# A change to a kernel

A Trainium2 kernel in raw Bass. Each change is traced through the code before it is run; then its result is given, and at the end why.

## The inputs

From the reference program:

~~~python
kernel_name = 'mk_hybrid_d1_jaxref_r8_8e816c'
~~~

The reference program's inputs, by name, type and shape:

~~~text
L0_attn_a_x: float32 [16, 256, 128]
L0_attn_a_Wq: float32 [128, 128]
L0_attn_a_bq: float32 [128]
L0_attn_a_Wk: float32 [128, 128]
L0_attn_a_bk: float32 [128]
L0_attn_a_Wv: float32 [128, 128]
L0_attn_a_bv: float32 [128]
L0_attn_a_Wo: float32 [128, 128]
L0_attn_a_bo: float32 [128]
L0_attn_a_W1: float32 [128, 512]
L0_attn_a_b1: float32 [512]
L0_attn_a_W2: float32 [512, 128]
L0_attn_a_b2: float32 [128]
L0_attn_a_g1: float32 [128]
L0_attn_a_beta1: float32 [128]
L0_attn_a_g2: float32 [128]
L0_attn_a_beta2: float32 [128]
L0_attn_b_Wq: float32 [128, 1024]
L0_attn_b_bq: float32 [1024]
L0_attn_b_Wk: float32 [128, 1024]
L0_attn_b_bk: float32 [1024]
L0_attn_b_Wv: float32 [128, 1024]
L0_attn_b_bv: float32 [1024]
L0_attn_b_Wo: float32 [1024, 128]
L0_attn_b_bo: float32 [128]
L0_ffn_Wqkv: float32 [384, 128]
L0_ffn_bqkv: float32 [384]
L0_ffn_Wo: float32 [128, 128]
L0_ffn_bo: float32 [128]
L0_ffn_g1: float32 [128]
L0_ffn_be1: float32 [128]
L0_ffn_g2: float32 [128]
L0_ffn_be2: float32 [128]
L0_ffn_Wg: float32 [8, 128]
L0_ffn_W1: float32 [8, 128, 512]
L0_ffn_b1: float32 [8, 512]
L0_ffn_W2: float32 [8, 512, 128]
L0_ffn_b2: float32 [8, 128]
~~~

## The kernel

This version passes the check below. Parts that the changes do not touch are left out, as marked.

~~~python
from contextlib import ExitStack
import numpy as np
import concourse.bass as bass
from concourse import mybir
F32 = mybir.dt.float32
I32 = mybir.dt.int32
U32 = mybir.dt.uint32
ALU = mybir.AluOpType
ACT = mybir.ActivationFunctionType
AX = mybir.AxisListType
P = 128
D = 128
S, B = 16, 256
T = S * B
NT = T // P
PAIRS = NT // 2
HA = 16
HM, DM = 4, 32
HB, DB = 16, 64
F = 512
FC = F // P
E = 8
# ... lines 23 to 34 stand in the diff
        body(i, i, lambda k: 0 <= i - k < n, lambda k, slots=unroll: (i - k) // slots)
    for i in range(first):
        peeled(i)
    if n > first:
        with eng.Fori(0, (n - first) // unroll) as j:
            for u in range(first, first + unroll):
                body(j * unroll + u, u, lambda k: True,
                     lambda k, slots=unroll: j * (unroll // slots) + (u - k) // slots)
    for i in range(n, n + depth - 1):
        peeled(i)
def after(eng, sem, count):
    if not (isinstance(count, int) and count <= 0):
        eng.wait_ge(sem, count)
def build(nc, A, out):
    ctx = ExitStack()
    with ctx:
        def sb(name, shape, dt=F32):
            return ctx.enter_context(nc.sbuf_tensor(name, shape, dt))
        def sem(name):
            return ctx.enter_context(nc.semaphore(name))
        bank = [ctx.enter_context(nc.psum_tensor(f"bank{b}", [P, 512], F32)) for b in range(4)]
        wide = ctx.enter_context(nc.psum_tensor("wide", [P, 2048], F32))
        bank += [wide[:, 512 * b:512 * (b + 1)] for b in range(4)]
        x1_dram = nc.dram_tensor("x1_dram", [T, D], F32)
        x2_dram = nc.dram_tensor("x2_dram", [T, D], F32)
# ... lines 60 to 66 stand in the diff
        minus1 = sb("minus1", [P, 1])
        hats = sb("hats", [P, 2, D])
        blk8 = sb("blk8", [P, P])
        far = sb("far", [P, 32])
        lower = sb("lower", [P, P])
# ... lines 72 to 80 stand in the diff
        token_f = sb("token_f", [P, NT])
        token = sb("token", [P, NT], U32)
# ... lines 83 to 93 left out
        bo = sb("bo", [P, D])
# ... lines 95 to 99 left out
        wg = sb("wg", [P, E])
        rf0 = sb("rf0", [P, D])
# ... lines 102 to 108 stand in the diff
        both_m = sb("both_m", [P, 3, 2, 6])
        mean = sb("mean", [P, 3, 2, 6])
        spread_m = sb("spread_m", [P, 3, 2, 6])
        rstd = sb("rstd", [P, 3, 6])
        shift = sb("shift", [P, 3, 2])
        z0 = sb("z0", [P, 3, 2, D])
        z1 = sb("z1", [P, 3, 2, D])
        zt = sb("zt", [P, 3, 2, 2 * P])
# ... lines 117 to 120 left out
        xout = sb("xout", [P, 3, 2, D])
# ... lines 122 to 127 left out
        hot = sb("hot", [P, 3, 2, E])
        gone = sb("gone", [P, 3, 2, E])
# ... lines 130 to 139 stand in the diff
        owner = sb("owner", [P, ET], I32)
        first_f = sb("first_f", [P, ET])
        first_row = sb("first_row", [P, ET], I32)
        dest = sb("dest", [P, 3, 1], U32)
        var_e = sb("var_e", [P, 3, 1])
        mv = sb("mv", [P, 3, 2])
        gram = sb("gram", [P, 3, P])
        m_sb = sb("m_sb", [P, 3, D])
        early = sb("early", [P, 6144])
        late = sb("late", [P, 6144])
        rows_f = sb("rows_f", [P, 2048])
        rows_e = sb("rows_e", [P, E * F])
        hid_f = sb("hid_f", [P, 2048])
        def parts(whole, *shapes):
            at, cut = 0, []
            for shape in shapes:
                size = int(np.prod(shape))
                part = whole[:, at:at + size]
                names = "abcdef"[:len(shape)]
                if len(shape) > 1:
                    part = part.rearrange(f"p ({' '.join(names)}) -> p {' '.join(names)}",
                                          **dict(zip(names[1:], shape[1:])))
                cut.append(part)
                at += size
            assert at <= whole.shape[1], at
            return cut
# ... lines 166 to 168 left out
        bias_b, fold_f = parts(late, (P,), (P,))
        wb_raw, wb_t = parts(early, (3, HB * DB), (3, HB // 2, D))
        bias_b2, row_f, row_a = parts(rows_f, (E * D,), (4 * D,), (3 * D,))
        bias_b1 = rows_e
        row_f, row_a, row_a2 = row_f[0:1], row_a[0:1], row_a2[0:1]
        k_r, exp_q, exp_k, kv, den, xres = parts(
# ... lines 175 to 184 stand in the diff
        const_step = sem("const_step")
        stats_init = sem("stats_init")
        programs = {"sync": [], "gpsimd": [], "scalar": [], "vector": [], "tensor": []}
        def on(engine):
            def add(f):
                programs[engine].append(f)
                return f
            return add
        @on("gpsimd")
        def _(pool):
            nc.gpsimd.memset(zero[:, :], 0.0).then_inc(const_step, 1)
            nc.gpsimd.memset(ones[:, :], 1.0).then_inc(const_step, 1)
            nc.gpsimd.memset(spread[:, :], ROW).then_inc(const_step, 1)
# ... lines 198 to 203 stand in the diff
                           allow_small_or_imprecise_dtypes=True).then_inc(const_step, 1)
            pool.wait_ge(const_step, 5)
            def select(out_, in_, pattern, base, mult, op, fill):
                return nc.gpsimd.affine_select(out=out_, in_=in_, compare_op=op, fill=fill, base=base,
                                               pattern=pattern, channel_multiplier=mult)
            select(ident[:, :], zero[:, 0:P], [[-1, P]], 0, 1, ALU.not_equal, 1.0).then_inc(const_step, 1)
            pool.wait_ge(const_step, 6)
            nc.gpsimd.tensor_scalar(centre[:, :], ident[:, :], 1.0, -1.0 / D, ALU.mult, ALU.add).then_inc(eyes_made, 1)
            select(lower[:, :], ones[:, :], [[1, P]], 0, -1, ALU.is_gt, 0.0).then_inc(const_step, 1)
            select(blk8[:, :], ones[:, :], [[-8, HA], [0, 8]], 0, 1, ALU.is_ge, 0.0).then_inc(const_step, 1)
            pool.wait_ge(const_step, 8)
# ... lines 215 to 223 stand in the diff
            select(rooms_row[:, :], rooms[:, :], [[0, E]], 0, -1, ALU.is_ge, 0.0).then_inc(const_step, 1)
            select(blk16, ones[:, :], [[-16, 8], [0, 16]], 0, 1, ALU.is_ge, 0.0).then_inc(const_step, 1)
            pool.wait_ge(const_step, 15)
            select(blk16, blk16, [[16, 8], [0, 16]], 15, -1, ALU.is_ge, 0.0).then_inc(const_step, 1)
            select(reached[:, :], ones[:, 0:7], [[-16, 7]], -16, 1, ALU.is_ge, 0.0).then_inc(const_step, 1)
            nc.gpsimd.iota(token_f[:, :], [[P // 16, NT]], base=0, channel_multiplier=B,
                           allow_small_or_imprecise_dtypes=True).then_inc(const_step, 1)
            pool.wait_ge(const_step, 18)
            nc.gpsimd.memset(z0[0:1, 0, 0, 0:1], 0.0).then_inc(consts_made, 1)
# ... lines 233 to 239 stand in the diff
            return v.rearrange("(n a) -> n a", a=1)
        X_PARTS = ((0, 2), (2, 8), (8, 16), (16, 24), (24, 32))
        x_in = [sem(f"x_in{n}") for n in range(len(X_PARTS))]
# ... lines 243 to 266 left out
        def _(sp):
            xs = a["x"].rearrange("s (h p) d -> p (s h) d", p=P)
            for n, (lo, hi) in enumerate(X_PARTS):
                sp.dma_start(xa[:, lo:hi, :], xs[:, lo:hi, :]).then_inc(x_in[n], 16)
                if n == 0:
                    for dst, src in loads_q:
                        sp.dma_start(dst, src).then_inc(w_q_in, 16)
# ... lines 274 to 284 stand in the diff
                act.dma_start(dst, src).then_inc(w_a_in, 16)
        rows_made = sem("rows_made")
        fold_step = sem("fold_step")
        folds_made = sem("folds_made")
        hat_done = sem("hat_done")
        hat_kept = sem("hat_kept")
# ... lines 291 to 296 stand in the diff
            nc.vector.tensor_scalar_add(row_a[0:1, 0:2 * D], row_a[0:1, 0:2 * D], 1.0).then_inc(rows_made, 1)
        def folds(dve):
            dve.wait_ge(w_a_in, 16 * len(loads_a))
            dve.wait_ge(consts_made, 1)
# ... lines 301 to 303 left out
            nc.vector.tensor_scalar(fold_f[:, :], centre[:, :], col[:, 2:3], col16[:, 3:4], ALU.mult,
                                    ALU.add).then_inc(folds_made, 1)
# ... lines 306 to 316 left out
        def hat(width, lhsT, rhs, bias, dst, **kw):
            return dict(width=width, parts=[(0, width, [(lhsT, rhs)] + ([(spread[:, :], bias)] if bias is not None else []))],
                        dst=dst, **kw)
# ... lines 320 to 324 left out
        turned = [dict(width=3 * D, turns=[(n * D, wf_raw[:, n, :], ident[:, :]) for n in range(3)], dst=wf_t[:, :]),
# ... lines 326 to 334 left out
        hats_f.append(dict(width=3 * HB // 2, turns=[(0, bias_b[0:24, :], ident[0:24, 0:24])], scale=ROW,
                           dst=cols_b[:, :, :].rearrange("p m c -> p (m c)")))
        hats_b = [dict(width=4 * P, dst=wb_t[:, m, c:c + 4, :], cols=cols_b[:, m, c:c + 4],
# ... lines 338 to 348 stand in the diff
                               parts=[(n * P, P, [(wb_t[lo:lo + DB, 2, h0 // 2 + n, :], wb_o[lo:lo + DB, h0 // 2 + n, :])])
                                      for n in range(4)]))
        N_F = N_A + len(hats_f)
        N_HATS = N_F + len(hats_b)
        hats_b1, hats_b2 = hats_b[:6], hats_b[6:]
# ... lines 354 to 367 left out
        def hat_copies(eng, jobs, first, of_vector=False):
            for n, job in enumerate(jobs, first):
# ... lines 370 to 374 left out
                dst = job["dst"]
# ... lines 376 to 387 left out
        def _(pe):
            pe.wait_ge(eyes_made, 1)
            pe.wait_ge(w_q_in, 16 * len(loads_q))
            pe.wait_ge(rows_made, 1)
            hat_products(pe, hats_a[:1], 0)
        @on("scalar")
        def _(act):
            hat_copies(act, hats_a[:1], 0)
# ... lines 396 to 399 left out
        def both(x, n):
            return x[:, bass.ds(n * 2, 2), :]
# ... lines 402 to 567 left out
                    bn([tile(xa, i * 2), tile(xa, i * 2 + 1)], c, 0, g["stats0"])
# ... lines 569 to 624 left out
        def _(pool):
            g = a_s
            def body(i, s, has, lap):
                c = s % 2
                if has(0) or has(6):
                    made = [(g["stats2"], i - 5)] * has(6) + [(g["stats0"], i + 1)] * has(0)
                    roots(pool, c, i, 0, 4, made, g["step"], g["rstd"])
                if has(3):
                    roots(pool, c, i - 3, 4, 6, [(g["stats1"], i - 2)], g["step1"], g["rstd1"])
                if has(5):
                    if isinstance(i, int) and i == 5:
                        pool.wait_ge(w_a_in, 16 * len(loads_a))
                    after(pool, g["x1"], i - 6)
                    nc.gpsimd.tensor_tensor(xres[:, (s - 5) % 2, :, :], both(xa, i - 5), b2a[:, :].unsqueeze(1).to_broadcast([P, 2, D]),
                                            ALU.add).then_inc(g["xres"], 1)
            pipeline(pool, PAIRS, A_DEPTH, 2, body, A_FIRST)
        @on("sync")
        def _(sp):
            g = a_s
            rows = x1_dram[:, :].rearrange("(h p s) d -> p h s d", p=P, s=S)
            def body(i, s, has, lap):
                if has(6):
                    sp.wait_ge(g["x1"], i - 5)
                    sp.dma_start(rows[:, :, bass.ds(i - 6, 1), :].rearrange("p h a d -> p h (a d)"),
                                 xout[:, s % 2, :, :]).then_inc(a_stored[s % 2], 16)
            pipeline(sp, PAIRS, A_DEPTH, 2, body, A_FIRST)
        HATS_FIRST = 10
        HATS_SOON = {1: (10, 12), 2: (12, 14), 3: (14, 16), 4: (16, 17)}
        assert len(hats_f) == HATS_SOON[4][1]
        @on("tensor")
        def _(pe):
            pe.wait_ge(w_o_in, 16 * len(loads_o))
            pe.wait_ge(a_s["tmp"], PAIRS - 1)
            pe.wait_ge(a_s["z1"], PAIRS)
            hat_products(pe, hats_f[:HATS_FIRST], N_A)
        @on("scalar")
        def _(act):
            hat_copies(act, hats_f[:HATS_FIRST], N_A)
        @on("vector")
        def _(dve):
            dve.wait_ge(w_o_in, 16 * len(loads_o))
            hat_copies(dve, hats_f[:HATS_FIRST], N_A, of_vector=True)
        def hats_between(n, i):
            lo, hi = HATS_SOON[i] if n == 0 and isinstance(i, int) and i in HATS_SOON else (0, 0)
# ... lines 669 to 674 left out
        sorted_ = [sem(f"m_sorted{k}") for k in range(3)]
        x_back = [sem(f"m_x{k}") for k in range(len(G_PARTS))]
        wb_in = sem("wb_in")
        totals, cleared = sem("m_totals"), sem("m_cleared")
        LAST = (PAIRS - 1) % 3
        M_BODIES = PAIRS + 4
        def clear_p(dve, hats):
            dve.wait_ge(hat_kept, hats)
            nc.vector.memset(p_t[:, :, :, :, :], 0.0).then_inc(p_cleared, 1)
# ... lines 684 to 689 stand in the diff
            TT, QK, VB, SB, WO, AV, GB, RB = (bank[k] for k in range(8))
            def laps(k):
                return 32 * n * len(range(k, PAIRS, 3))
            @on("sync")
            def _(sp):
                for sem_, count in stored_before:
                    sp.wait_ge(sem_, count)
                rows = src_dram[:, :].rearrange("(t p) d -> p t d", p=P)
                for k, (lo, hi) in enumerate(G_PARTS):
                    sp.dma_start(xa[:, lo:hi, :], rows[:, lo:hi, :]).then_inc(x_back[k], 16)
            @on("tensor")
            def _(pe):
                g = m_s
                def body(i, s, has, lap):
                    c1, c2, c3, c4 = ((s - k) % 3 for k in (1, 2, 3, 4))
# ... lines 705 to 781 left out
            def _(act):
                g = m_s
                def body(i, s, has, lap):
                    c1, c2, c3 = ((s - k) % 3 for k in (1, 2, 3))
# ... lines 786 to 789 left out
                    if has(1) or has(5):
                        act.wait_ge(g["turned"], ob + i)
                        lo, hi = (0 if has(1) else 1), (2 if has(5) else 1)
# ... lines 793 to 826 left out
            def _(dve):
                g = m_s
                def body(i, s, has, lap):
                    c, c1, c2, c3, c4 = ((s - k) % 3 for k in (0, 1, 2, 3, 4))
# ... lines 831 to 835 left out
                        bn([tile(xa, i * 2), tile(xa, i * 2 + 1)], c, 0, g["stats0"])
# ... lines 837 to 931 left out
            def _(pool):
                g = m_s
                def body(i, s, has, lap):
                    made = [(g["stats0"], o + i + 1)] * has(0) + [(g["stats1"], o + i - 3)] * has(4)
                    if has(0) or has(4):
                        roots(pool, s % 3, ob + i, 0, 4, made, g["step"], g["rstd"])
                    if has(0):
                        pool.wait_ge(g["rstd"], ob + i + 1)
                        nc.gpsimd.tensor_tensor(shift[:, s % 3, :], mean[:, s % 3, 0, 0:2], rstd[:, s % 3, 0:2],
# ... lines 941 to 946 stand in the diff
                    if has(6):
                        after(pool, sorted_[s % 3], lap(6) * 32 + laps(s % 3))
                        nc.gpsimd.tensor_tensor(pay[:, s % 3, :, D:2 * D], both(xa, i - 6),
                                                b2f[:, :].unsqueeze(1).to_broadcast([P, 2, D]), ALU.add).then_inc(g["pay_x"], 1)
                    if has(7):
                        c = (s - 7) % 3
                        for t in range(2):
                            nc.gpsimd.indirect_dma_start(
# ... lines 955 to 962 stand in the diff
            @on("vector")
            def _(dve):
                made = [n * R_STEPS]
                def link(instruction):
                    made[0] += 1
                    instruction.then_inc(r_step, 1)
                    dve.wait_ge(r_step, made[0])
                def over_j(x):
# ... lines 971 to 1014 stand in the diff
        loaded = [sem(f"e_loaded{k}") for k in range(ZS)]
        stored = [sem(f"e_stored{k}") for k in range(3)]
        def times(k, slots, n):
            return 16 * n * len(range(k, ET, slots))
        def experts(n, target):
            o = n * ET
            DEPTH, FIRST = 6, 12
# ... lines 1022 to 1024 left out
            def _(pool):
                g = e_s
                def body(i, s, has, lap):
                    if has(5):
                        pool.wait_ge(g["y"], o + i - 4)
                        pool.wait_ge(g["dest"], o + i - 4)
                    if has(3):
                        pool.wait_ge(g["var"], o + i - 2)
                        nc.gpsimd.tensor_tensor(rstd[:, s % 3, 0:1], var_e[:, s % 3, :], half_neg[:, 0:1],
                                                ALU.pow).then_inc(g["rstd"], 1)
                    if has(5):
# ... lines 1036 to 1048 stand in the diff
                    at = sp.value_load(first_row[0:1, bass.ds(i, 1)], min_val=0, max_val=E * ROOM)
                    sp.dma_start(zs[:, s % ZS, :], sorted_dram[n][bass.ds(at, P), :]).then_inc(loaded[s % ZS], 16)
                pipeline(sp, ET, 1, ZS, body, FIRST)
            @on("tensor")
            def _(pe):
                g = e_s
                def body(i, s, has, lap):
                    c, c1, c2 = s % 3, (s - 1) % 3, (s - 2) % 3
# ... lines 1057 to 1059 left out
                        nc.tensor.transpose(TB[:, 0:P], zs[:, s % ZS, 0:D], ident[:, :]).then_inc(g["turned"], 1)
# ... lines 1061 to 1086 left out
            def _(act):
                g = e_s
                def body(i, s, has, lap):
                    c, c1 = s % 3, (s - 1) % 3
                    if has(0):
                        act.wait_ge(g["turned"], o + i + 1)
                        nc.scalar.activation(zt[:, c, 0, 0:P], TB[:, 0:P], ACT.Copy, bias=HAT).then_inc(g["zt"], 1)
# ... lines 1094 to 1096 left out
                                             ACT.Relu).then_inc(g["relu_a"], 1)
                    if has(0):
                        after(act, g["hid_b"], o + i - 2)
# ... lines 1100 to 1106 stand in the diff
                g = e_s
                def body(i, s, has, lap):
                    c, c1 = s % 3, (s - 1) % 3
                    if has(0):
                        e = dve.value_load(owner[0:1, bass.ds(i, 1)], min_val=0, max_val=E - 1)
# ... lines 1112 to 1121 left out
                    if has(4):
                        dve.wait_ge(g["rstd"], o + i - 3)
                        nc.vector.scalar_tensor_tensor(out=tmp[:, c1, 0, :], in0=VB[c1][:, 0:P], scalar=mv[:, c1, 0:1],
                                                       in1=g2f[:, :], op0=ALU.subtract, op1=ALU.mult).then_inc(g["tmp"], 1)
# ... lines 1126 to 1128 left out
                    if has(4):
                        dve.wait_ge(g["tmp"], o + i - 3)
# ... lines 1131 to 1137 stand in the diff
                    if has(0):
# ... lines 1139 to 1153 stand in the diff
                for k in range(3):
                    sp.wait_ge(stored[k], times(k, 3, 1))
                rows = x2_dram[:, :].rearrange("(t p) d -> p t d", p=P)
                for k, (lo, hi) in enumerate(G_PARTS):
# ... lines 1158 to 1167 stand in the diff
                g = b_s
                def body(i, s, has, lap):
                    roots(pool, s % 3, i, 0, 2, [(g["stats0"], i + 1)], g["step"], g["rstd"])
                    pool.wait_ge(g["z0"], i + 1)
                    nc.gpsimd.tensor_tensor(z1[:, s % 3, :, :], z0[:, s % 3, :, :], hats[:, :, :], ALU.add).then_inc(g["z"], 1)
                pipeline(pool, PAIRS, 1, 3, body, FIRST)
                clear_k(pool, hat_kept, N_HATS)
# ... lines 1175 to 1205 stand in the diff
                        for t in range(2):
# ... lines 1207 to 1224 stand in the diff
                g = b_s
# ... lines 1226 to 1266 stand in the diff
                pipeline(dve, PAIRS, DEPTH, 3, body, FIRST)
                clear_p(dve, N_HATS)
            return [(b_stored[k], 16 * len(range(k, PAIRS, 3))) for k in range(3)]
        a_done = [(s_, 16 * (PAIRS // 2)) for s_ in a_stored]
# ... lines 1271 to 1283 stand in the diff
        def _(dve):
            hat_copies(dve, hats_b1, N_F, of_vector=True)
        experts(0, x2_dram[:, :])
        @on("tensor")
        def _(pe):
            hat_products(pe, hats_b2, N_F + len(hats_b1))
        @on("scalar")
        def _(act):
            hat_copies(act, hats_b2, N_F + len(hats_b1))
# ... lines 1293 to 1297 left out
        def _(sp):
            for k in range(3):
                sp.wait_ge(stored[k], times(k, 3, 2))
        block = ctx.enter_context(nc.Block())
        @block.sync
        def _(eng):
            for stage in programs["sync"]:
                stage(eng)
        @block.gpsimd
        def _(eng):
            for stage in programs["gpsimd"]:
                stage(eng)
        @block.scalar
        def _(eng):
            for stage in programs["scalar"]:
                stage(eng)
        @block.vector
        def _(eng):
            for stage in programs["vector"]:
                stage(eng)
        @block.tensor
        def _(eng):
            for stage in programs["tensor"]:
                stage(eng)
# ... lines 1322 to 1333 left out
~~~

## The check

Each version is built for the chip and then run in the instruction-level simulator with its race detector on. The run must end, and the outputs must be finite and agree with the reference within bounds. A version can fail by a data race, a semaphore race, a deadlock, NaN or inf, wrong values, a read of memory that it has not written, or a refusal by the build. The simulator fills memory that was never written with NaN and refuses most reads of bytes that still belong to an earlier tile. The race detector takes semaphore waits and drains, with what follows from them, as order. Queue order serves between TensorE's matmuls and transposes, except in the row-tile case below; on another engine it does not order a compute instruction's write after an earlier compute instruction's read, whatever the distance. It also counts as data races, when nothing orders them, two engines on one PSUM bank and 32-partition quadrant, reads included; two matmuls from different row tiles of one tiling mode into one bank and quadrant; and two Pool instructions in which different Q7 cores both read or both write the same 16 partitions, the cores being counted from each operand's start partition. A wait on an engine's compute instruction covers its earlier compute instructions. Most reads of SBUF or PSUM bytes last written under another tensor's name are refused, padding included.

## Change 1, to the kernel above

~~~diff
--- before.py
+++ after.py
@@ -23,12 +23,15 @@
 ET = (T + E * (P - 1)) // P
 EW = F + F + D
 ZS = 9
-ROOM = T + 2 * P
+ROOM = (ET + 2) * P
+DROP = 4
 PAY = 2 * D + 1
 HAT = 0.125
 ROW = 1.0 / (D * HAT)
 EPS = 1e-5
 FAR = -1e30
+NOWHERE = 1 << 20
+PAD_RUN = 4
 def pipeline(eng, n, depth, unroll, body, first):
     assert first >= depth - 1 and (n - first) % unroll == 0
     def peeled(i):
@@ -60,7 +63,7 @@
         x3_dram = nc.dram_tensor("x3_dram", [T, D], F32)
         sorted_dram = [nc.dram_tensor(f"sorted{n}_dram", [P + E * ROOM, PAY], F32) for n in range(2)]
         ident = sb("ident", [P, P])
-        zero = sb("zero", [P, PAY - D])
+        zero = sb("zero", [P, P])
         spread = sb("spread", [1, P])
         half_neg = sb("half_neg", [P, 8])
         minus_half = sb("minus_half", [P, 2, 6])
@@ -72,9 +75,10 @@
         ones = sb("ones", [P, P])
         rank_w = sb("rank_w", [P, E])
         upto = sb("upto", [P, E, E])
-        steps = sb("steps", [P, NT])
+        rooms_up = sb("rooms_up", [P, E])
         tile_no = sb("tile_no", [P, ET])
         rooms = sb("rooms", [P, E])
+        at_row = sb("at_row", [P, 1])
         rooms_row = sb("rooms_row", [P, E])
         reached = sb("reached", [P, 7])
         b_low = sb("b_low", [P, 1])
@@ -102,7 +106,7 @@
         we = sb("we", [P, E, EW])
         ident4 = ident[:, :].unsqueeze(1).to_broadcast([P, 4, P])
         wb_o = sb("wb_o", [P, HB // 2, D])
-        qk_t = sb("qk_t", [P, HB, D])
+        wk = sb("wk", [P, HB * DB])
         vo = sb("vo", [P, HB, D])
         xa = sb("xa", [P, NT, D])
         stats = sb("stats", [P, 3, 6, 6])
@@ -130,10 +134,11 @@
         place = sb("place", [P, 2, E])
         pos = sb("pos", [P, 3, 2], U32)
         room_end = sb("room_end", [P, E])
-        pad_at = sb("pad_at", [P, E], I32)
+        room_last = sb("room_last", [P, E])
         n_tiles = sb("n_tiles", [P, E])
         ends = sb("ends", [P, E])
-        skip = sb("skip", [P, E])
+        tile_off = sb("tile_off", [P, E])
+        drop = sb("drop", [P, DROP + ET])
         beyond = sb("beyond", [P, ET])
         tile_of = sb("tile_of", [P, ET])
         owner_f = sb("owner_f", [P, ET])
@@ -175,10 +180,11 @@
             early[:, 0:HALF], (2, 2, P), (2, 2 * P), (2, 2, P), (2, 2, P), (2, 2 * P), (2, 2, D))
         hid, = parts(hid_f, (2, FC, 2 * P))
         k_x, p_t = parts(early, (3, 2, 4, HM, 32), (3, 2, HM, P))
-        we_t, over, owner_m, skip_m, ends_m = parts(late, (3, EW), (E, NT), (ET, E), (ET, E), (E, E))
+        we_t, passed, rows_m, rows_c, ends_m = parts(late, (3, EW), (ET, 1 + E), (ET, E), (ET, E), (E, E))
         pay, zs = parts(rows_e, (3, 2, PAY), (ZS, PAY))
         hid_e, = parts(hid_f, (3, FC, P))
-        u_sb, = parts(late, (3, HB * D))
+        pad_rows, = parts(hid_f[0:P // PAD_RUN], (PAD_RUN, PAY))
+        xw, fac = parts(late, (3, HB * DB), (3, HB // 2, D))
         blk16 = att_t[:, 0, 0:P]
         consts_made = sem("consts_made")
         eyes_made = sem("eyes_made")
@@ -198,6 +204,7 @@
             nc.gpsimd.memset(half_neg[:, :], -0.5).then_inc(const_step, 1)
             nc.gpsimd.memset(hats[:, :, :], HAT)
             nc.gpsimd.memset(minus1[:, :], -1.0)
+            nc.gpsimd.iota(at_row[:, :], [[0, 1]], base=0, channel_multiplier=1, allow_small_or_imprecise_dtypes=True)
             nc.gpsimd.memset(minus_half[:, :, :], -0.5)
             nc.gpsimd.memset(stats[:, :, :, :], 1.0).then_inc(stats_init, 1)
             nc.gpsimd.iota(rooms[:, :], [[ROOM, E]], base=P, channel_multiplier=0,
@@ -215,9 +222,8 @@
             select(blk8[:, :], blk8[:, :], [[8, HA], [0, 8]], 7, -1, ALU.is_ge, 0.0).then_inc(const_step, 1)
             nc.gpsimd.iota(rank_w[:, :], [[-1, E]], base=E, channel_multiplier=0,
                            allow_small_or_imprecise_dtypes=True).then_inc(const_step, 1)
-            nc.gpsimd.iota(steps[:, :], [[P, NT]], base=0, channel_multiplier=0,
-                           allow_small_or_imprecise_dtypes=True).then_inc(const_step, 1)
-            nc.gpsimd.iota(tile_no[:, :], [[1, ET]], base=0, channel_multiplier=0,
+            nc.gpsimd.tensor_scalar(rooms_up[:, :], rooms[:, :], 1.0, (1.0 - P) / 2, ALU.mult, ALU.add).then_inc(const_step, 1)
+            nc.gpsimd.iota(tile_no[:, :], [[P, ET]], base=0, channel_multiplier=0,
                            allow_small_or_imprecise_dtypes=True).then_inc(const_step, 1)
             select(upto[:, :, :], ones[:, 0:E * E].rearrange("p (e f) -> p e f", e=E), [[1, E], [-1, E]], 0, 0,
                    ALU.is_ge, 0.0).then_inc(const_step, 1)
@@ -233,7 +239,6 @@
         w_q_in = sem("w_q_in")
         w_a_in = sem("w_a_in")
         w_o_in = sem("w_o_in")
-        firsts_out = sem("firsts_out")
         def row(v):
             return v.rearrange("(a n) -> a n", a=1)
         def column(v):
@@ -274,11 +279,6 @@
                     sp.wait_ge(w_a_in, 16 * len(loads_a))
             for dst, src in loads_o:
                 sp.dma_start(dst, src).then_inc(w_o_in, 16)
-            sp.wait_ge(consts_made, 1)
-            for d in sorted_dram:
-                for lo, hi in ((0, D), (D, PAY)):
-                    sp.dma_start(d[0:E * ROOM, :].rearrange("(e r) d -> e r d", e=E)[:, 0:1, lo:hi].rearrange("e a d -> (e a) d"),
-                                 zero[0:E, 0:hi - lo]).then_inc(firsts_out, 16)
         @on("scalar")
         def _(act):
             for dst, src in loads_a:
@@ -291,6 +291,7 @@
         ones_col = sem("ones_col")
         tokens_made = sem("tokens_made")
         k_cleared, p_cleared = sem("k_cleared"), sem("p_cleared")
+        pads_zeroed, pads_made = sem("pads_zeroed"), sem("pads_made")
         @on("vector")
         def _(dve):
             dve.wait_ge(w_q_in, 16 * len(loads_q))
@@ -338,11 +339,9 @@
                         parts=[(n * P, P, [(wb_raw[:, m, (c + n) * P:(c + n + 1) * P], centre[:, :])])
                                for n in range(4)]) for m in range(3) for c in (0, 4)]
         N_T = N_A + len(hats_f) + len(hats_b)
-        for h0 in (0, 1, 8, 9):
-            lo = DB * (h0 % 2)
-            hats_b.append(dict(width=4 * P, dst=qk_t[:, h0:h0 + 7:2, :], after=N_T,
-                               parts=[(n * P, P, [(wb_t[lo:lo + DB, 1, h0 // 2 + n, :], wb_t[lo:lo + DB, 0, h0 // 2 + n, :])])
-                                      for n in range(4)]))
+        for c in (0, 4):
+            hats_b.append(dict(width=4 * P, dst=wk[:, c * P:(c + 4) * P], after=N_T,
+                               turns=[(n * P, wb_t[:, 1, c + n, :], ident[:, :]) for n in range(4)]))
         for h0 in (0, 1, 8, 9):
             lo = DB * (h0 % 2)
             hats_b.append(dict(width=4 * P, dst=vo[:, h0:h0 + 7:2, :], scale=DB ** -0.5,
@@ -684,6 +683,10 @@
         def clear_k(pool, sem_, count):
             pool.wait_ge(sem_, count)
             nc.gpsimd.memset(k_x[:, :, :, :, :, :], 0.0).then_inc(k_cleared, 1)
+        def make_guard(pool):
+            nc.gpsimd.memset(pad_rows[:, :, 0:2 * D], 0.0).then_inc(pads_zeroed, 1)
+            pool.wait_ge(pads_zeroed, 1)
+            nc.gpsimd.memset(pad_rows[:, :, 2 * D:].bitcast(U32), NOWHERE).then_inc(pads_made, 1)
         def attention_block(n, src_dram, stored_before):
             o, ob = n * PAIRS, n * M_BODIES
             DEPTH, FIRST = 8, 7
@@ -941,6 +944,8 @@
                                                 ALU.mult).then_inc(g["shift"], 1)
                     if n == 0 and isinstance(i, int) and i == 0:
                         clear_k(pool, a_s["x1"], PAIRS)
+                    if n == 0 and isinstance(i, int) and i == 5:
+                        make_guard(pool)
                     if has(7):
                         for made in ("pay_z", "pay_x", "pay_t", "pos"):
                             pool.wait_ge(g[made], o + i - 6)
@@ -955,8 +960,10 @@
                                 sorted_dram[n][:, :], bass.IndirectOffsetOnAxis(ap=pos[:, c, t:t + 1], axis=0),
                                 pay[:, c, t, :], None).then_inc(sorted_[c], 16)
                 pipeline(pool, PAIRS, DEPTH, 3, body, FIRST)
-        r_step, padded_at, tabled, padded = (sem("r_" + k) for k in ("step", "padded_at", "tabled", "padded"))
-        R_STEPS = 14
+        r_step, tabled, guarded = (sem("r_" + k) for k in ("step", "tabled", "guarded"))
+        R_STEPS = 19
+        ROUND = 3.0 * 2 ** 29
+        assert P == 128
         REPEAT = 16
         assert ET - NT < REPEAT <= NT
         def table(n):
@@ -971,44 +978,34 @@
                     return x.unsqueeze(1).to_broadcast([P, ET, E])
                 dve.wait_ge(totals, n + 1)
                 link(nc.vector.tensor_copy(room_end[:, :], bank[7][:, 0:E]))
-                nc.vector.tensor_copy(pad_at[:, :], room_end[:, :]).then_inc(padded_at, 1)
-                link(nc.vector.tensor_tensor(room_end[:, :], room_end[:, :], rooms[:, :], ALU.subtract))
-                link(nc.vector.tensor_tensor(over[:, :, :], room_end[:, :].unsqueeze(2).to_broadcast([P, E, NT]),
-                                             steps[:, :].unsqueeze(1).to_broadcast([P, E, NT]), ALU.is_gt))
-                link(nc.vector.tensor_reduce(out=n_tiles[:, :], in_=over[:, :, :], axis=AX.X, op=ALU.add))
+                nc.vector.memset(passed[:, :, 0:1], 1.0)
+                link(nc.vector.tensor_tensor(n_tiles[:, :], room_end[:, :], rooms_up[:, :], ALU.subtract))
+                nc.vector.tensor_scalar_add(room_last[:, :], room_end[:, :], float(-P))
+                link(nc.vector.tensor_scalar_add(n_tiles[:, :], n_tiles[:, :], ROUND))
+                link(nc.vector.tensor_scalar_add(n_tiles[:, :], n_tiles[:, :], -ROUND))
                 link(nc.vector.tensor_tensor(ends_m[:, :, :], upto[:, :, :], n_tiles[:, :].unsqueeze(1).to_broadcast([P, E, E]),
                                              ALU.mult))
                 link(nc.vector.tensor_reduce(out=ends[:, :], in_=ends_m[:, :, :], axis=AX.X, op=ALU.add))
-                link(nc.vector.tensor_scalar(beyond[:, :], tile_no[:, :], ends[:, E - 1:E], float(-REPEAT), ALU.is_ge,
+                nc.vector.tensor_tensor(tile_off[:, :], rooms[:, :], n_tiles[:, :], ALU.add)
+                link(nc.vector.tensor_scalar(beyond[:, :], tile_no[:, :], ends[:, E - 1:E], float(-REPEAT * P), ALU.is_ge,
                                              ALU.mult))
+                link(nc.vector.tensor_tensor(tile_off[:, :], tile_off[:, :], ends[:, :], ALU.subtract))
                 link(nc.vector.tensor_tensor(tile_of[:, :], tile_no[:, :], beyond[:, :], ALU.add))
-                link(nc.vector.tensor_tensor(owner_m[:, :, :], tile_of[:, :].unsqueeze(2).to_broadcast([P, ET, E]),
-                                             over_j(ends[:, :]), ALU.is_ge))
-                link(nc.vector.tensor_reduce(out=owner_f[:, :], in_=owner_m[:, :, :], axis=AX.X, op=ALU.add))
+                over_e = tile_of[:, :].unsqueeze(2).to_broadcast([P, ET, E])
+                link(nc.vector.tensor_tensor(rows_m[:, :, :], over_e, over_j(tile_off[:, :]), ALU.add))
+                link(nc.vector.tensor_tensor(passed[:, :, 1:], over_e, over_j(ends[:, :]), ALU.is_ge))
+                link(nc.vector.tensor_tensor(rows_c[:, :, :], rows_m[:, :, :], over_j(room_last[:, :]), ALU.min))
+                link(nc.vector.tensor_tensor(rows_c[:, :, :], rows_c[:, :, :], passed[:, :, 0:E], ALU.mult))
+                link(nc.vector.tensor_reduce(out=first_f[:, :], in_=rows_c[:, :, :], axis=AX.X, op=ALU.max))
+                nc.vector.tensor_copy(first_row[:, :], first_f[:, :]).then_inc(tabled, 1)
+                link(nc.vector.tensor_reduce(out=owner_f[:, :], in_=passed[:, :, 1:], axis=AX.X, op=ALU.add))
                 nc.vector.tensor_copy(owner[:, :], owner_f[:, :]).then_inc(tabled, 1)
-                link(nc.vector.tensor_scalar(skip[:, :], n_tiles[:, :], float(-P), float(ROOM), ALU.mult, ALU.add))
-                link(nc.vector.tensor_tensor(skip_m[:, :, :], owner_m[:, :, :], over_j(skip[:, :]), ALU.mult))
-                link(nc.vector.tensor_reduce(out=first_f[:, :], in_=skip_m[:, :, :], axis=AX.X, op=ALU.add))
-                link(nc.vector.scalar_tensor_tensor(out=first_f[:, :], in0=tile_of[:, :], scalar=float(P),
-                                                    in1=first_f[:, :], op0=ALU.mult, op1=ALU.add))
-                nc.vector.tensor_scalar_add(first_row[:, :], first_f[:, :], float(P)).then_inc(tabled, 1)
+                link(nc.vector.tensor_tensor(rows_m[:, :, :], rows_m[:, :, :], passed[:, :, 0:E], ALU.mult))
+                link(nc.vector.tensor_reduce(out=owner_f[:, :], in_=rows_m[:, :, :], axis=AX.X, op=ALU.max))
+                link(nc.vector.tensor_tensor(owner_f[:, :], owner_f[:, :], first_f[:, :], ALU.subtract))
+                link(nc.vector.tensor_scalar(drop[:, DROP:], owner_f[:, :], at_row[:, 0:1], float(NOWHERE), ALU.is_gt,
+                                             ALU.mult))
                 assert made[0] == (n + 1) * R_STEPS, made
-            @on("sync")
-            def _(sp):
-                pads(sp, 0)
-            @on("scalar")
-            def _(act):
-                pads(act, 1)
-            def pads(eng, parity):
-                if n == 0:
-                    eng.wait_ge(firsts_out, 16 * 2 * 2)
-                for k in range(3):
-                    eng.wait_ge(sorted_[k], 32 * (n + 1) * len(range(k, PAIRS, 3)))
-                eng.wait_ge(padded_at, n + 1)
-                for e in range(parity, E, 2):
-                    end = eng.value_load(pad_at[0:1, e:e + 1], min_val=P + e * ROOM, max_val=P + e * ROOM + T)
-                    eng.dma_start(sorted_dram[n][bass.ds(end, P), :],
-                                  sorted_dram[n][bass.ds((end - 1) // P * P, 1), :].to_broadcast([P, PAY])).then_inc(padded, 16)
         e_s = {k: sem("e_" + k) for k in (
             "turned", "zt", "w1", "w2", "hid_a", "hid_b", "relu_a", "relu_b", "v", "stats", "agg", "var",
             "rstd", "tmp", "dest", "y")}
@@ -1036,13 +1033,15 @@
                         c = (s - 5) % 3
                         nc.gpsimd.indirect_dma_start(
                             target, bass.IndirectOffsetOnAxis(ap=dest[:, c, :], axis=0), xout[:, c, 0, :],
-                            None).then_inc(stored[(s - 5) % 3], 16)
+                            None, bounds_check=T - 1, oob_is_err=False).then_inc(stored[(s - 5) % 3], 16)
                 pipeline(pool, ET, DEPTH, 3, body, 6)
             @on("sync")
             def _(sp):
                 g = e_s
-                sp.wait_ge(padded, (n + 1) * 16 * E)
-                sp.wait_ge(tabled, (n + 1) * 2)
+                sp.wait_ge(tabled, n * 2 + 1)
+                for k in range(3):
+                    sp.wait_ge(sorted_[k], 32 * (n + 1) * len(range(k, PAIRS, 3)))
+                sp.wait_ge(guarded, 16 * 2 * E)
                 def body(i, s, has, lap):
                     after(sp, g["y"], o + i + 1 - ZS)
                     after(sp, g["dest"], o + i + 1 - ZS)
@@ -1100,7 +1099,7 @@
                         e = act.value_load(owner[0:1, bass.ds(i, 1)], min_val=0, max_val=E - 1)
                         nc.scalar.activation(we_t[:, c, 0:F], we[:, bass.ds(e, 1), 0:F].rearrange("p a n -> p (a n)"),
                                              ACT.Copy).then_inc(g["w1"], 1)
-                act.wait_ge(tabled, n * 2 + 1)
+                act.wait_ge(tabled, n * 2 + 2)
                 pipeline(act, ET, 2, 3, body, 6)
             @on("vector")
             def _(dve):
@@ -1131,7 +1130,7 @@
                         if has(7):
                             dve.wait_ge(stored[(s - 7) % 3], lap(7, 3) * 16 + (times((s - 7) % 3, 3, n) + 16))
                         row = zs[:, (s - 4) % ZS, :]
-                        nc.vector.tensor_copy(dest[:, c1, :], row[:, 2 * D:].bitcast(U32)).then_inc(g["dest"], 1)
+                        nc.vector.tensor_tensor(dest[:, c1, :], row[:, 2 * D:].bitcast(U32), drop[:, bass.ds(i, 1)], ALU.add).then_inc(g["dest"], 1)
                         nc.vector.scalar_tensor_tensor(out=xout[:, c1, 0, :], in0=tmp[:, c1, 0, :],
                                                        scalar=rstd[:, c1, 0:1], in1=row[:, D:2 * D], op0=ALU.mult,
                                                        op1=ALU.add).then_inc(g["y"], 1)
@@ -1139,15 +1138,17 @@
                         after(dve, g["v"], o + i - 2)
                         nc.vector.tensor_copy(we_t[:, c, F:], we[:, bass.ds(e, 1), F:].rearrange("p a n -> p (a n)"))\
                             .then_inc(g["w2"], 1)
-                dve.wait_ge(tabled, n * 2 + 1)
+                dve.wait_ge(tabled, n * 2 + 2)
                 pipeline(dve, ET, 5, ZS, body, FIRST)
         def block_b():
             b_s = {k: sem("b_" + k) for k in (
-                "stats0", "step", "rstd", "z0", "z", "turned", "zt", "gram", "gram_kept", "u", "u_a", "u_b", "bo", "m", "m_kept",
+                "stats0", "step", "rstd", "z0", "z", "turned", "zt", "gram", "gram_kept", "xw", "xw_kept", "fac", "fac_kept",
+                "bo", "m", "m_kept",
                 "out", "x3")}
             b_stored = [sem(f"b_stored{k}") for k in range(3)]
-            DEPTH, FIRST = 5, 7
+            DEPTH, FIRST = 4, 7
             TB, MB, OB = bank[0], bank[1], bank[2]
+            XW, FAC = wide[:, 0:1024], wide[:, 1024:2048]
             G_COLS = slice(256, 384)
             @on("sync")
             def _(sp):
@@ -1158,10 +1159,10 @@
                     sp.dma_start(xa[:, lo:hi, :], rows[:, lo:hi, :]).then_inc(x_back[k], 16)
                 x3_rows = x3_dram[:, :].rearrange("(h p s) d -> p h s d", p=P, s=S)
                 def body(i, s, has, lap):
-                    if has(4):
-                        sp.wait_ge(b_s["x3"], i - 3)
-                        sp.dma_start(x3_rows[:, :, bass.ds(i - 4, 1), :].rearrange("p h a d -> p h (a d)"),
-                                     xout[:, (s - 4) % 3, :, :]).then_inc(b_stored[(s - 4) % 3], 16)
+                    if has(3):
+                        sp.wait_ge(b_s["x3"], i - 2)
+                        sp.dma_start(x3_rows[:, :, bass.ds(i - 3, 1), :].rearrange("p h a d -> p h (a d)"),
+                                     xout[:, s % 3, :, :]).then_inc(b_stored[s % 3], 16)
                 pipeline(sp, PAIRS, DEPTH, 3, body, FIRST)
             @on("gpsimd")
             def _(pool):
@@ -1175,31 +1176,15 @@
             @on("tensor")
             def _(pe):
                 g = b_s
-                def heads(some, c):
-                    for h in some:
-                        last = nc.tensor.matmul(MB[:, 0:P], qk_t[:, h, :], u_sb[:, c, h * D:(h + 1) * D],
-                                                start=(h == 0), stop=(h == HB - 1))
-                    return last
                 def body(i, s, has, lap):
-                    c1, c2, c3 = ((s - k) % 3 for k in (1, 2, 3))
+                    c, c1, c2 = ((s - k) % 3 for k in (0, 1, 2))
                     if has(2):
                         pe.wait_ge(g["gram_kept"], i - 1)
-                        after(pe, g["u_a"], i - 2)
-                        after(pe, g["u_b"], i - 2)
-                        for k in range(4):
-                            last = nc.tensor.matmul(wide[:, 512 * k:512 * (k + 1)], gram[:, c2, :],
-                                                    vo[:, 4 * k:4 * k + 4, :].rearrange("p h d -> p (h d)"),
+                        after(pe, g["xw_kept"], i - 2)
+                        for k in range(2):
+                            last = nc.tensor.matmul(XW[:, 512 * k:512 * (k + 1)], gram[:, c2, :], wk[:, 512 * k:512 * (k + 1)],
                                                     start=True, stop=True)
-                            if k == 1:
-                                last.then_inc(g["u"], 1)
-                        last.then_inc(g["u"], 1)
-                    if has(4):
-                        pe.wait_ge(g["m_kept"], i - 3)
-                        after(pe, g["x3"], i - 4)
-                        for t in range(2):
-                            last = nc.tensor.matmul(OB[:, t * P:(t + 1) * P], zt[:, c1, 0, t * P:(t + 1) * P],
-                                                    m_sb[:, c1, :], start=True, stop=True)
-                        last.then_inc(g["out"], 1)
+                        last.then_inc(g["xw"], 1)
                     if has(1):
                         pe.wait_ge(g["z"], i)
                         after(pe, g["gram_kept"], i - 1)
@@ -1207,18 +1192,33 @@
                             last = nc.tensor.transpose(TB[:, t * P:(t + 1) * P], z1[:, c1, t, :], ident[:, :])
                         last.then_inc(g["turned"], 1)
                     if has(3):
-                        pe.wait_ge(g["u_a"], i - 2)
-                        pe.wait_ge(g["u_b"], i - 2)
+                        pe.wait_ge(g["fac_kept"], i - 2)
                         after(pe, g["m_kept"], i - 3)
-                        heads(range(HB // 2), c3)
+                        for k in range(HB // 2):
+                            last = nc.tensor.matmul(MB[:, 0:P], wb_t[:, 0, k, :], fac[:, c, k, :], start=(k == 0),
+                                                    stop=(k == HB // 2 - 1))
+                        last.then_inc(g["m"], 1)
                     if has(1):
                         pe.wait_ge(g["zt"], i)
                         for t in range(2):
                             last = nc.tensor.matmul(TB[:, G_COLS], z1[:, c1, t, :], z1[:, c1, t, :], start=(t == 0),
                                                     stop=(t == 1))
                         last.then_inc(g["gram"], 1)
-                    if has(3):
-                        heads(range(HB // 2, HB), c3).then_inc(g["m"], 1)
+                    if has(2):
+                        pe.wait_ge(g["xw_kept"], i - 1)
+                        after(pe, g["fac_kept"], i - 2)
+                        for h in range(HB):
+                            lo = DB * (h % 2)
+                            last = nc.tensor.matmul(FAC[lo:lo + DB, (h // 2) * D:(h // 2 + 1) * D],
+                                                    xw[:, c2, h * DB:(h + 1) * DB], vo[:, h, :], start=True, stop=True)
+                        last.then_inc(g["fac"], 1)
+                    if has(3):
+                        pe.wait_ge(g["m_kept"], i - 2)
+                        after(pe, g["x3"], i - 3)
+                        for t in range(2):
+                            last = nc.tensor.matmul(OB[:, t * P:(t + 1) * P], zt[:, c, 0, t * P:(t + 1) * P],
+                                                    m_sb[:, c, :], start=True, stop=True)
+                        last.then_inc(g["out"], 1)
                 pipeline(pe, PAIRS, DEPTH, 3, body, FIRST)
             @on("scalar")
             def _(act):
@@ -1226,41 +1226,41 @@
                 def body(i, s, has, lap):
                     c1, c2, c3 = ((s - k) % 3 for k in (1, 2, 3))
                     if has(2):
-                        act.wait_ge(g["u"], i * 2 - 3)
-                        nc.scalar.activation(u_sb[:, c2, 0:1024], wide[:, 0:1024], ACT.Copy).then_inc(g["u_a"], 1)
+                        act.wait_ge(g["xw"], i - 1)
+                        nc.scalar.activation(xw[:, c2, :], XW, ACT.Copy).then_inc(g["xw_kept"], 1)
                     if has(1):
                         act.wait_ge(g["turned"], i)
                         nc.scalar.activation(zt[:, c1, 0, :], TB[:, 0:256], ACT.Copy).then_inc(g["zt"], 1)
                         act.wait_ge(g["gram"], i)
                         nc.scalar.activation(gram[:, c1, :], TB[:, G_COLS], ACT.Copy).then_inc(g["gram_kept"], 1)
-                pipeline(act, PAIRS, DEPTH - 2, 3, body, FIRST)
+                pipeline(act, PAIRS, DEPTH - 1, 3, body, FIRST)
             @on("vector")
             def _(dve):
                 g = b_s
                 def body(i, s, has, lap):
                     c, c1, c2 = ((s - k) % 3 for k in (0, 1, 2))
-                    if has(4):
-                        dve.wait_ge(g["m"], i - 3)
-                        nc.vector.tensor_tensor(m_sb[:, c1, :], MB[:, 0:P], bo[:, :], ALU.add).then_inc(g["m_kept"], 1)
                     if has(0):
                         if isinstance(i, int):
                             for k, (lo, _) in enumerate(G_PARTS):
                                 if 2 * i == lo or (i == FIRST - 1 and lo > 2 * i):
                                     dve.wait_ge(x_back[k], 32)
                         bn([tile(xa, i * 2), tile(xa, i * 2 + 1)], c, 0, g["stats0"])
-                    if has(2):
-                        dve.wait_ge(g["u"], i * 2 - 2)
-                        nc.vector.tensor_copy(u_sb[:, c2, 1024:2048], wide[:, 1024:2048]).then_inc(g["u_b"], 1)
-                    if has(4):
-                        dve.wait_ge(g["out"], i - 3)
-                        after(dve, b_stored[c1], lap(4) * 16)
-                        nc.vector.tensor_tensor(xout[:, c1, :, :], OB[:, 0:256].rearrange("p (t d) -> p t d", t=2),
-                                                both(xa, i - 4), ALU.add).then_inc(g["x3"], 1)
+                    if has(3):
+                        dve.wait_ge(g["m"], i - 2)
+                        nc.vector.tensor_tensor(m_sb[:, c, :], MB[:, 0:P], bo[:, :], ALU.add).then_inc(g["m_kept"], 1)
                     if has(0):
                         dve.wait_ge(g["rstd"], i + 1)
                         for t in range(2):
                             last = normalise(z0[:, c, t, :], tile(xa, i * 2 + t), c, t)
                         last.then_inc(g["z0"], 1)
+                    if has(2):
+                        dve.wait_ge(g["fac"], i - 1)
+                        nc.vector.tensor_copy(fac[:, c2, :, :].rearrange("p c d -> p (c d)"), FAC).then_inc(g["fac_kept"], 1)
+                    if has(3):
+                        dve.wait_ge(g["out"], i - 2)
+                        after(dve, b_stored[c], lap(3) * 16)
+                        nc.vector.tensor_tensor(xout[:, c, :, :], OB[:, 0:256].rearrange("p (t d) -> p t d", t=2),
+                                                both(xa, i - 3), ALU.add).then_inc(g["x3"], 1)
                 dve.wait_ge(w_o_in, 16 * len(loads_o))
                 nc.vector.tensor_scalar_mul(bo[:, :], bo[:, :], ROW).then_inc(g["bo"], 1)
                 dve.wait_ge(g["bo"], 1)
@@ -1271,13 +1271,21 @@
         attention_block(0, x1_dram, a_done)
         @on("sync")
         def _(sp):
+            sp.wait_ge(pads_made, 1)
+            for n in range(2):
+                starts = sorted_dram[n][0:E * ROOM, :].rearrange("(e r) d -> e r d", r=ROOM)[:, 0:P, :]
+                for e in range(E):
+                    sp.dma_start(starts[e].rearrange("(a r) d -> a (r d)", r=PAD_RUN),
+                                 pad_rows[:, :, :].rearrange("a r d -> a (r d)")).then_inc(guarded, 16)
+        @on("sync")
+        def _(sp):
             sp.wait_ge(m_s["att"], PAIRS)
             for m, w in enumerate(("Wq", "Wk", "Wv")):
                 sp.dma_start(wb_raw[:, m, :], b[w]).then_inc(wb_in, 16)
         @on("tensor")
         def _(pe):
             pe.wait_ge(wb_in, 16 * 3)
-            pe.wait_ge(padded_at, 1)
+            pe.wait_ge(r_step, 1)
             hat_products(pe, hats_b1, N_F)
         table(0)
         @on("vector")
~~~

### Trace

1. Hunks in order.
   - Constants: ROOM goes from T+2P to (ET+2)·P, and DROP, NOWHERE and PAD_RUN are new.
   - Buffers: `steps`, `pad_at`, `skip` and `qk_t` leave. `rooms_up`, `at_row`, `room_last`, `tile_off`, `drop` and `wk` enter. `late` is recut as `we_t, passed, rows_m, rows_c, ends_m` and `xw, fac`; `pad_rows` is cut from `hid_f`.
   - Constants on Pool: `at_row`, `rooms_up`, and `tile_no` in steps of P.
   - `firsts_out` DMAs leave; `make_guard` and the `guarded` DMAs enter.
   - Hats: four `qk_t` jobs become two `wk` jobs.
   - `table`: rewritten; `pads` and `padded_at` leave.
   - Experts: scatter with `bounds_check`, new `tabled`/`sorted_`/`guarded` waits, `dest` plus `drop`.
   - Block B: XW in `wide[:, 0:1024]`, FAC in `wide[:, 1024:2048]`, depth 4.

2. Sizes. ET = (4096+1016)//128 = 39 and ROOM = 41·128 = 5248. EW = 1152, so the `late` cut is 3456+351+312+312+64 = 4495 of 6144. `xw, fac` is 3072+3072 = 6144 exactly. `pad_rows` is 4·257 = 1028 of 2048 on 32 partitions. `qk_t` frees 8 KiB per partition and `wk` takes 4 KiB, so space shrinks.

3. `const_step`: five increments precede `wait_ge(const_step, 5)` (zero, ones, spread, half_neg, rooms), so `rooms` has landed before `rooms_up` reads it. `rooms_up` takes the place of the `steps` increment, so 15 and 18 still hold. `at_row` has no increment, but later waited Pool instructions cover it, and the vector engine waits `consts_made`.

4. Rounding. `rooms_up` = rooms − 63.5, so `n_tiles` starts at count + 63.5. ROUND = 3·2^29 lies between 2^30 and 2^31, where an fp32 step is 128. Count 0 gives 63.5 → 0; 1 gives 64.5 → 128; 128 gives 191.5 → 128; 129 gives 192.5 → 256. That is the ceiling in rows. The add and subtract are separate linked instructions through an fp32 tile, so the rounding takes place.

5. Table indices. `tile_off` = rooms + n_tiles − ends, which is room start less the preceding ends. `passed[:, j, e]` is 1 for e = 0 and otherwise tile ≥ ends[e−1]; the owner is the largest passed e, empty groups included. Could an earlier group win the max? Clamped, it is at most room_end − 128, below the owner's start − 127. Unclamped, it is at most rooms[e'] + 38·128 = rooms[e'] + 4864, less than rooms[e'] + 5248. The larger ROOM makes that bound enough. A group of 5 rows in room 0 gives first row 133 − 128 = 5, within bounds.

6. `drop` = (unclamped − clamped > p)·2^20. For that group the difference is 123, so partitions 0..122 are dropped and 123..127 are the five tokens. This needs `bank[7]` right on every partition, not only 0. `rooms_row` is nonzero on partition 0 alone, which suits a sum broadcast over all partitions, but the lines that form the bank are left out, so this stays a residual risk.

7. Link count: copy 1, difference 2, rounding 3 and 4, ends_m 5, ends 6, beyond 7, tile_off 8, tile_of 9, rows_m 10, passed 11, min 12, mult 13, first_f 14, owner_f 15, rows_m 16, max 17, subtract 18, drop 19. `R_STEPS = 19` matches. Unlinked instructions (`passed` memset, `room_last`, `tile_off`) are each followed by a linked one before their reader, whose wait covers them. `owner_f` is rewritten at 17 while the `owner` copy read it; step 16's wait lies between. `tabled` rises first for `first_row`, then `owner`; sync waits 2n+1 and the others 2n+2, matching what each loads.

8. Guard rows. Does the `pad_rows` memset race with stage A's `hid`? Pool has already run `clear_k(pool, a_s["x1"], PAIRS)` at i = 0, and `x1` follows the hidden products. The two memsets touch disjoint columns from partition 0. The DMA waits `pads_made`. Rows e·5248..+128 lie before room e (start 128+e·5248) and past room e−1's at most 4096 tokens, so scatters do not touch them. 16 DMAs × 16 = 256 = `16 * 2 * E`. `hid_e` overwrites `pad_rows` only after `zs` loads, which wait for `guarded`.

9. Removed `pads` waits: `firsts_out` and `padded` go with their writes, and `sorted_` moves to sync ahead of the loads. `pe.wait_ge(r_step, 1)` stands in for `padded_at` and is met once bank 7 has been copied. One engine increments `r_step`.

10. `dest`: U32 token plus fp32 drop is at most 2^21, exact in the vector engine's fp32 arithmetic as the Trainium skill states it. At index i the tile is i−4, column DROP+(i−4) = i; the last is 42 of 43. Out-of-range rows are skipped by `oob_is_err=False`. Guard rows have zero payload; is the variance zero, with an infinite power? The variance line is left out; `bias=HAT` still feeds the bias rows, so nothing printed shows an infinity. Beyond-tiles repeat the ones 16 earlier with identical values, and `stored` waits order the rewrites.

11. Block B algebra. `wk` is the transpose of `wb_t[:,1]`; XW = gram·Wk, FAC_h = Wk_hᵀ·gram·vo_h, and MB sums `wb_t[:,0,k]ᵀ·fac[k]` over eight 128-row chunks, equal to the old sum. FAC matmuls have K = 128 and 64 output partitions at 0 or 64: column tiles, no differing row tiles. Each is a single start/stop group, so clearing bits over its bank harms nothing, by the PSUM zone rule of the Trainium skill.

12. `wb_t` now lives through block B; it aliases `p_t`. `clear_p` follows the vector pipeline, whose last `wait_ge(g["out"], 16)` comes after every MB product. `clear_k` touches only the `wb_raw` half. `vo` and `wk` come from scalar copies preceding `gram_kept`.

13. Block B trips. At i = 3: PE does XW(1), turn(2), MB(0) after `fac_kept` ≥ 1 from vector trip 2, gram(2), FAC(1), then OUT(0) after `m_kept` ≥ 1. The vector does m_kept(0), z0(3), fac_kept(1), x3(0), in matching order, so no cycle. At i = 10, `zt` slot 1 holds pair 7 for OUT; pair 10 overwrites it in trip 11 after a later turn. Last i = 18: OUT(15), x3 = 16. Is `z1` of pair i written before gram(i−3) is read? The vector waits `m` ≥ i−2 before z0, after PE's gram(i−3). XW, FAC and MB rewrites wait `xw_kept`, `fac_kept`, `m_kept`. (16−7)%3 = 0 suits the pipeline.

14. Hats: N_T still counts the six weight jobs; N_HATS falls by two by its own length. The transpose jobs use the form already used by `turned`; the `after` handling lies in left-out lines.

15. Weighing: no ordering gap, count error or illegal operand appears. The riskiest new access is block B's late read of `wb_t` under `p_t`, closed by `dve.wait_ge(g["out"], i - 2)` ahead of `clear_p`. Remaining doubt lies in bank 7 on all partitions and skipped scatters. The forecast is a pass.

Verdict before the run: it passes the check (chance of passing: 80 in 100).

### Result

The version passed the check. It also gave the right result on a Trainium2 chip.

## Why change 1 passed

A near version failed with a data race:

~~~text
RaceCondition: Single-core race (core 0)
WRITE(x2_dram) without proper synchronization with prior op WRITE(x2_dram) that updates e_stored0 to 32, but this WRITE only waited on e_stored0 >= 16. Both are SDMA packets (numbered per (queue, engine) ring, over the whole run, in the order their producers registered them): prior is packet #35 on SWDGE queue 0 (qPoolDynamic) engine 5; current is packet #36 on SWDGE queue 0 (qPoolDynamic) engine 0: different SDMA engines of one queue, and nothing but a waited semaphore orders packets across engines. Remedy: wait the earlier DMA's semaphore before issuing the later one, or keep every packet of [cut]
[cut]
~~~

From that version to this one (the hunks that bear on the fault; 4 others are left out):

~~~diff
--- before.py
+++ after.py
@@ -137,4 +139,5 @@
         ends = sb("ends", [P, E])
         tile_off = sb("tile_off", [P, E])
+        drop = sb("drop", [P, DROP + ET])
         beyond = sb("beyond", [P, ET])
         tile_of = sb("tile_of", [P, ET])
@@ -202,4 +205,5 @@
             nc.gpsimd.memset(hats[:, :, :], HAT)
             nc.gpsimd.memset(minus1[:, :], -1.0)
+            nc.gpsimd.iota(at_row[:, :], [[0, 1]], base=0, channel_multiplier=1, allow_small_or_imprecise_dtypes=True)
             nc.gpsimd.memset(minus_half[:, :, :], -0.5)
             nc.gpsimd.memset(stats[:, :, :, :], 1.0).then_inc(stats_init, 1)
@@ -991,10 +995,15 @@
                 link(nc.vector.tensor_tensor(rows_m[:, :, :], over_e, over_j(tile_off[:, :]), ALU.add))
                 link(nc.vector.tensor_tensor(passed[:, :, 1:], over_e, over_j(ends[:, :]), ALU.is_ge))
-                link(nc.vector.tensor_tensor(rows_m[:, :, :], rows_m[:, :, :], over_j(room_last[:, :]), ALU.min))
-                link(nc.vector.tensor_tensor(rows_m[:, :, :], rows_m[:, :, :], passed[:, :, 0:E], ALU.mult))
-                link(nc.vector.tensor_reduce(out=first_f[:, :], in_=rows_m[:, :, :], axis=AX.X, op=ALU.max))
+                link(nc.vector.tensor_tensor(rows_c[:, :, :], rows_m[:, :, :], over_j(room_last[:, :]), ALU.min))
+                link(nc.vector.tensor_tensor(rows_c[:, :, :], rows_c[:, :, :], passed[:, :, 0:E], ALU.mult))
+                link(nc.vector.tensor_reduce(out=first_f[:, :], in_=rows_c[:, :, :], axis=AX.X, op=ALU.max))
                 nc.vector.tensor_copy(first_row[:, :], first_f[:, :]).then_inc(tabled, 1)
                 link(nc.vector.tensor_reduce(out=owner_f[:, :], in_=passed[:, :, 1:], axis=AX.X, op=ALU.add))
                 nc.vector.tensor_copy(owner[:, :], owner_f[:, :]).then_inc(tabled, 1)
+                link(nc.vector.tensor_tensor(rows_m[:, :, :], rows_m[:, :, :], passed[:, :, 0:E], ALU.mult))
+                link(nc.vector.tensor_reduce(out=owner_f[:, :], in_=rows_m[:, :, :], axis=AX.X, op=ALU.max))
+                link(nc.vector.tensor_tensor(owner_f[:, :], owner_f[:, :], first_f[:, :], ALU.subtract))
+                link(nc.vector.tensor_scalar(drop[:, DROP:], owner_f[:, :], at_row[:, 0:1], float(NOWHERE), ALU.is_gt,
+                                             ALU.mult))
                 assert made[0] == (n + 1) * R_STEPS, made
         e_s = {k: sem("e_" + k) for k in (
@@ -1122,5 +1131,5 @@
                             dve.wait_ge(stored[(s - 7) % 3], lap(7, 3) * 16 + (times((s - 7) % 3, 3, n) + 16))
                         row = zs[:, (s - 4) % ZS, :]
-                        nc.vector.tensor_copy(dest[:, c1, :], row[:, 2 * D:].bitcast(U32)).then_inc(g["dest"], 1)
+                        nc.vector.tensor_tensor(dest[:, c1, :], row[:, 2 * D:].bitcast(U32), drop[:, bass.ds(i, 1)], ALU.add).then_inc(g["dest"], 1)
                         nc.vector.scalar_tensor_tensor(out=xout[:, c1, 0, :], in0=tmp[:, c1, 0, :],
                                                        scalar=rstd[:, c1, 0:1], in1=row[:, D:2 * D], op0=ALU.mult,
~~~

The easiest place to break is a group's short last tile. It is clamped by `ALU.min` with `room_last`, so it re-reads rows that the group's previous tile already covered. With 133 rows in room 0, the tiles start at 128 and, after clamping from 256, at 133, so rows 133 to 255 are handled twice.

The near version built `dest` with a plain `tensor_copy`, so both scatters wrote those tokens' rows of `x2_dram`. Its vector waits reach back only to the scatter three tiles earlier, through `stored[(s - 7) % 3]`. The message fits: the prior write brings `e_stored0` to 32 (tile 3), while the later one had waited only for 16. The later one is likely tile 4, since the message does not name tiles.

Here `rows_m` stays unclamped and `rows_c` is clamped. Their difference of 123 is compared with `at_row`, so partitions 0 to 122 gain `NOWHERE` in `drop`. The `ALU.add` into `dest`, with `bounds_check=T - 1, oob_is_err=False`, skips them, leaving each row one writer among neighbouring tiles.

The rule comes from the message, and the Trainium skill's DMA page agrees: with no drain between two such scatters, only a waited semaphore orders their writes across DMA engines.

The trace in hindsight. The forecast was right. Step 6 decided it, with the mask 0..122 recounted correctly, but only for a group of 5 rows, where the masked rows are guard rows. The same arithmetic removes the overlap with a previous tile of the same group. The trace never raised that overlap, which is the near version's race: step 10 treated only the repeated tiles, and step 15 called the `wb_t` read the riskiest.



Steps 6, 10 and 14 leaned on left-out lines: `bank[7]` on all partitions, the variance line, and the `after` handling. The pass settles all three for this run's inputs, as it does the skipping of out-of-range scatters.

To carry over. When a change clamps a last tile back over rows that an earlier tile covers, check that the duplicated rows' scatters are masked or wait for the earlier scatter's semaphore, and test a group longer than one tile as well as a short one.
